# A change to a kernel

A Trainium2 kernel in raw Bass. Each change is traced through the code before it is run; then its result is given, and at the end why.

## The inputs

From the reference program:

~~~python
kernel_name = 'mk_recurrent_d2_jaxref_r8_e2d2df'
~~~

The reference program's inputs, by name, type and shape:

~~~text
L0_attn_x: float32 [2, 2048, 128]
L0_attn_Wq: float32 [128, 128]
L0_attn_bq: float32 [128]
L0_attn_Wk: float32 [128, 128]
L0_attn_bk: float32 [128]
L0_attn_Wv: float32 [128, 128]
L0_attn_bv: float32 [128]
L0_attn_Wo: float32 [128, 128]
L0_attn_bo: float32 [128]
L0_attn_rw: float32 [16, 8, 64]
L0_ffn_Wg: float32 [128, 8]
L0_ffn_W1: float32 [8, 128, 256]
L0_ffn_b1: float32 [8, 256]
L0_ffn_W2: float32 [8, 256, 128]
L0_ffn_b2: float32 [8, 128]
L1_attn_rope_cos: float32 [508, 4]
L1_attn_rope_sin: float32 [508, 4]
L1_attn_wq: float32 [128, 128]
L1_attn_wk: float32 [128, 128]
L1_attn_wv: float32 [128, 128]
L1_attn_wo: float32 [128, 128]
L1_attn_q_norm_w: float32 [8]
L1_attn_k_norm_w: float32 [8]
L1_ffn_Wg: float32 [128, 8]
L1_ffn_bg: float32 [8]
L1_ffn_W1: float32 [8, 128, 512]
L1_ffn_W2: float32 [8, 512, 128]
~~~

## The kernel

This version passes the check below. Parts that the changes do not touch are left out, as marked.

~~~python
from contextlib import ExitStack
import concourse.bass as bass
from concourse import mybir
F32 = mybir.dt.float32
BF16 = mybir.dt.bfloat16
ALU = mybir.AluOpType
ACT = mybir.ActivationFunctionType
X_AXIS = mybir.AxisListType.X
P = 128
BATCH, SEQ, D = 2, 2048, 128
TOK = BATCH * SEQ
TILES = TOK // P
CHUNK = 512
CHUNKS = TOK // CHUNK
TPC = CHUNK // P
HEADS = 16
DK = D // HEADS
PAIRS = HEADS // 2
# ... lines 19 to 22 left out
PARTS = 3
GROUPS = 4
GT = TILES // GROUPS
# ... lines 26 to 33 left out
HEAD_ROWS = 64
# ... lines 35 to 38 left out
def bc(ap, shape):
    return ap.to_broadcast(shape)
def stage_semaphores(k, ctx, stage, again=False):
    nc, taken = k.nc, []
    if not again:
        return lambda name: k.whole.enter_context(nc.semaphore(stage + name))
    def clear(failed, *_):
        if failed:
            return
        with nc.Block() as block:
            @block.gpsimd
            def _(pool):
                for semaphore in taken:
                    pool.sem_clear(semaphore)
    def sem(name):
        taken.append(ctx.enter_context(nc.semaphore(stage + name)))
        return taken[-1]
    ctx.push(clear)
    return sem
def constants(k, pool):
    cleared = k.cleared
    for ap, value in k.clear:
        pool.memset(ap, value).then_inc(k.rw_cleared, 1)
    pool.memset(k.ident[:, :], 0.0).then_inc(cleared, 1)
    pool.memset(k.identb[:, :], 0.0).then_inc(cleared, 1)
    pool.memset(k.ones[:, :], 1.0)
    pool.memset(k.before[:, :], 1.0).then_inc(cleared, 1)
    pool.memset(k.zeros[:, :], 0.0).then_inc(k.zeros_ready, 1)
    pool.iota(k.number[:, :], [[1, SLOT_TILES0]], base=0, channel_multiplier=0, allow_small_or_imprecise_dtypes=True)
# ... lines 68 to 74 stand in the diff
    for m in (k.ident, k.identb):
        pool.affine_select(out=m[:, :], in_=m[:, :], compare_op=ALU.not_equal, fill=1.0, base=0,
                           pattern=[[-1, P]], channel_multiplier=1).then_inc(cleared, 1)
    n += 2
    pool.wait_ge(cleared, n)
    pool.memset(k.pair_mask[0:FEAT, 0:DK], 1.0).then_inc(cleared, 1)
    pool.wait_ge(cleared, n + 1)
    pool.memset(k.pair_mask[FEAT:P, DK:2 * DK], 1.0).then_inc(cleared, 1)
# ... lines 83 to 89 stand in the diff
    with ExitStack() as ctx:
        sem = stage_semaphores(k, ctx, f"{tag}_")
        xc = ctx.enter_context(nc.sbuf_tensor(f"{tag}_centred", [P, TILES, D], F32))
        sq = rows if rows is not None else ctx.enter_context(nc.sbuf_tensor(f"{tag}_squares", [P, TILES, D], F32))
        st = ctx.enter_context(nc.sbuf_tensor(f"{tag}_stats", [P, 5, TILES], F32))
        total, mean, var, root, rstd = (st[:, i, :] for i in range(5))
        summed, centred, squared, varred, rooted, scaled, normed, turned, evacuated = (
            sem(n) for n in ("summed", "centred", "squared", "varred", "rooted", "scaled", "normed",
                             "turned", "evacuated"))
        block = ctx.enter_context(nc.Block())
        def tiles(g):
            return slice(g * GT, (g + 1) * GT)
        if load is not None:
            @block.sync
            def _(sp):
                if x_dram is not None:
                    k.load_gate(sp)
                    x_tiles = x_dram.rearrange("b (t p) d -> p (b t) d", p=P)
                    for g in range(GROUPS):
                        sp.dma_start(x[:, tiles(g), :], x_tiles[:, tiles(g), :]).then_inc(k.x_in[g], 16)
                load(sp)
# ... lines 111 to 134 left out
        def _(pool):
            if x_dram is not None:
                constants(k, pool)
            for g in range(GROUPS):
                pool.wait_ge(scaled, g + 1)
                nc.gpsimd.tensor_tensor(sq[:, tiles(g), :], xc[:, tiles(g), :],
                                        bc(rstd[:, tiles(g)].unsqueeze(2), [P, GT, D]), ALU.mult).then_inc(normed, 1)
# ... lines 142 to 160 left out
        def _(pe):
            if x_dram is not None:
                pe.wait_ge(k.cleared, k.identities_cleared)
            for g in range(GROUPS):
                pe.wait_ge(normed, g + 1)
                for c in (2 * g, 2 * g + 1):
                    if c >= 7:
                        pe.wait_ge(evacuated, c - 6)
                    for t in range(TPC):
                        mm = nc.tensor.transpose(bank[:, 1 + c % 7, t * P:(t + 1) * P], sq[:, c * TPC + t, :], k.ident[:, :])
# ... lines 171 to 178 left out
def keys_and_routing(k, w, r0, rows, sorted_dram, qT, num_w, den_w, corrections):
    nc = k.nc
    xnT, bank = k.xnT, k.bank
    with ExitStack() as ctx:
        sem = stage_semaphores(k, ctx, "kr_", again=True)
        sb = lambda name, shape, dt=F32: ctx.enter_context(nc.sbuf_tensor(f"kr_{name}", shape, dt))
        RING = 2
# ... lines 186 to 197 left out
        tiles = sb("tiles", [P, 3, EXPERTS])
        past = sb("past", [P, SLOT_TILES0, EXPERTS])
        at = sb("at", [P, SLOT_TILES0])
        one = sb("one", [P, TILES])
        (cleared, q_ready, k_ready, v_ready, q_out, k_out, v_out, feat_ready, feat_out, kv_done, kv_taken, kvT_ready,
         weights_out, sums_ready, sums_out, stepped, exp_ready, exped, hot_ready, counted, slot_ready) = (
            sem(n) for n in ("cleared", "q_ready", "k_ready", "v_ready", "q_out", "k_out", "v_out", "feat_ready",
                             "feat_out", "kv_done", "kv_taken", "kvT_ready", "weights_out", "sums_ready", "sums_out",
                             "stepped", "exp_ready", "exped", "hot_ready", "counted", "slot_ready"))
        scattered = k.whole.enter_context(nc.semaphore("kr_scattered"))
        block = ctx.enter_context(nc.Block())
        COUNT_BANK, P_BANK, F_BANK, KV_BANK = 0, 1, 3, 7
        U = TILES // 2
        U_BATCH = U // BATCH
# ... lines 212 to 214 left out
        def _(sp):
            k.load_late_weights(sp)
        @block.gpsimd
        def _(pool):
            pool.memset(v[:, :, :, 2 * DK + 1:32], 0.0).then_inc(cleared, 1)
            pool.memset(v[:, :, :, 2 * DK:2 * DK + 1], 1.0).then_inc(cleared, 1)
            pool.memset(eps[:, :], EPS).then_inc(cleared, 1)
            pool.memset(num_w[:, :, :, :], 0.0).then_inc(cleared, 1)
            pool.memset(den_w[:, :, :, :], 0.0).then_inc(cleared, 1)
            pool.wait_ge(k.zeros0_stored, 16 * ZERO_STORES)
            for i in range(2):
                pool.wait_ge(slot_ready, i + 1)
                for t in range(TILES):
                    pool.indirect_dma_start(sorted_dram, bass.IndirectOffsetOnAxis(ap=r0.slot[i][:, t:t + 1], axis=0),
                                            rows[:, t, :], None).then_inc(scattered, 16)
            pool.wait_ge(scattered, 16 * 2 * TILES)
        @block.tensor
        def _(pe):
            k.wait_weights(pe)
            def project(n):
                at = n * CHUNK
                x_in = xnT[:, at:at + CHUNK]
                if n:
                    pe.wait_ge(k_out, n)
                nc.tensor.matmul(bank[:, P_BANK + 3 * n % 2, :], w.Wq[:, :], x_in, start=True, stop=True).then_inc(q_ready, 1)
                if n:
                    pe.wait_ge(v_out, n)
                nc.tensor.matmul(bank[:, P_BANK + (3 * n + 1) % 2, :], w.Wk[:, :], x_in, start=True, stop=True).then_inc(k_ready, 1)
                pe.wait_ge(q_out, n + 1)
                for t in range(TPC):
                    mm = nc.tensor.matmul(bank[:, P_BANK + (3 * n + 2) % 2, t * P:(t + 1) * P], xnT[:, at + t * P:at + (t + 1) * P],
                                          w.Wv[:, :], start=True, stop=True)
                mm.then_inc(v_ready, 1)
# ... lines 248 to 466 left out
def sorted_pairs_of_experts(k, WB, r0, sorted_dram, made_dram):
    nc = k.nc
    bank = k.bank
    R = 3
    HB = HIDDEN0 // P
    FROM = (0, 4, 12, 24, 36, 48, 60, 68, SLOT_TILES0)
    NG = len(FROM) - 1
    NT = SLOT_TILES0 // TPC
    TR = 3
    with ExitStack() as ctx:
        sem = stage_semaphores(k, ctx, "ep_", again=True)
        sb = lambda name, shape, dt=F32: ctx.enter_context(nc.sbuf_tensor(f"ep_{name}", shape, dt))
# ... lines 479 to 485 left out
        block = ctx.enter_context(nc.Block())
        H_BANK, Y_BANK, T_BANK = 0, 3, 6
# ... lines 488 to 491 left out
        def _(sp):
            for g in range(NG):
                sp.dma_start(group(g), dram_tiles(sorted_dram, g)).then_inc(x_in[g], 16)
            for g in range(NG):
                sp.wait_ge(y_out, FROM[g + 1])
                sp.dma_start(dram_tiles(made_dram, g), group(g)).then_inc(made_stored, 16)
            sp.wait_ge(made_stored, 16 * NG)
# ... lines 499 to 579 left out
def queries_and_gate(k, w, r0, made_dram, qT, num_w, den_w, corrections, y):
    nc = k.nc
    bank = k.bank
    with ExitStack() as ctx:
        sem = stage_semaphores(k, ctx, "qg_", again=True)
        sb = lambda name, shape, dt=F32: ctx.enter_context(nc.sbuf_tensor(f"qg_{name}", shape, dt))
        RING = 2
# ... lines 587 to 589 left out
        product = sb("product", [P, 2, CHUNK])
        gathered = [k.whole.enter_context(nc.semaphore(f"qg_gathered{n}")) for n in range(CHUNKS)]
        (feat_ready, feat_out, sums_ready, den_out, inverted, out_ready, s_ready, s_out, scaled, summed, gate_ready, gated, added) = (
            sem(n) for n in ("feat_ready", "feat_out", "sums_ready", "den_out", "inverted", "out_ready", "s_ready", "s_out",
                             "scaled", "summed", "gate_ready", "gated", "added"))
        block = ctx.enter_context(nc.Block())
        F_BANK, N_BANK, D_BANK, S_BANK = 0, 4, 6, 7
        @block.gpsimd
        def _(pool):
            for t in range(TILES):
                for i in range(2):
                    pool.indirect_dma_start(y[i][:, t, :], None, made_dram,
                                            bass.IndirectOffsetOnAxis(ap=r0.slot[i][:, t:t + 1], axis=0)).then_inc(gathered[t // TPC], 16)
# ... lines 603 to 626 left out
            def project(n):
                pe.wait_ge(out_ready, n + 1)
                if n:
                    pe.wait_ge(s_out, n)
                for t in range(TPC):
                    mm = nc.tensor.matmul(bank[:, S_BANK, t * P:(t + 1) * P], outT[:, n % 2, t * P:(t + 1) * P], w.Wo[:, :],
                                          start=True, stop=True)
                mm.then_inc(s_ready, 1)
# ... lines 635 to 665 left out
            def gate(n):
                act.wait_ge(summed, (n + 1) * TPC)
                at = y[0][:, n * TPC:(n + 1) * TPC, :]
                nc.scalar.activation(at, at, ACT.Silu).then_inc(gate_ready, 1)
# ... lines 670 to 723 left out
    to = (k.queries, k.keys)[i][pair % 2]
    b, p = divmod(pair, PAIRS)
    for h in range(2):
        of = slice(2 * DK * p + DK * h, 2 * DK * p + DK * (h + 1))
# ... lines 728 to 733 left out
def route_and_operands(k, w, bg, rows, r, sorted_dram, slots_of, U, V):
    nc = k.nc
    bank, xnT = k.bank, k.xnT
    TG = 2
    COLS = TG * P
    NG = TOK // COLS
    GB = SEQ // COLS
    ROPED = TPC // TG
    R = 2
    QK = 2 * D
    with ExitStack() as ctx:
        sem = stage_semaphores(k, ctx, "ro_")
        sb = lambda name, shape, dt=F32: ctx.enter_context(nc.sbuf_tensor(f"ro_{name}", shape, dt))
# ... lines 747 to 752 left out
        tiles = sb("tiles", [P, 3, EXPERTS])
        past = sb("past", [P, SLOT_TILES, EXPERTS])
        at = sb("at", [P, SLOT_TILES])
        one = sb("one", [P, TILES])
# ... lines 757 to 773 left out
        block = ctx.enter_context(nc.Block())
        wide = [P, TILES, EXPERTS]
        NW = TILES * EXPERTS
        SUM_BANK, COUNT_BANK = 6, 7
        V_BANK, T_BANK = 2, 6
# ... lines 779 to 786 left out
        def _(sp):
            sp.wait_ge(scattered, 16 * TILES)
            for i, (a, b) in enumerate(SLOT_GROUPS):
                sp.dma_start(slots_of(a, b), sorted_dram[a * P:b * P, :].rearrange("(j p) d -> p j d", p=P)).then_inc(k.slots_in[i], 16)
        @block.gpsimd
        def _(pool):
            pool.wait_ge(k.zeros_stored, 16 * 8)
            pool.wait_ge(slot_ready, 1)
            for t in range(TILES):
                pool.indirect_dma_start(sorted_dram, bass.IndirectOffsetOnAxis(ap=r.slot[:, t:t + 1], axis=0),
                                        rows[:, t, :], None).then_inc(scattered, 16)
# ... lines 798 to 800 left out
            def project(g):
                if g >= 2:
                    pe.wait_ge(scaled, g - 1)
                    pe.wait_ge(v_out, g - 1)
                for t in range(TG):
                    at = g * COLS + t * P
                    nc.tensor.matmul(bank[:, first_bank(g) + t, 0:QK], xnT[:, at:at + P], w.wqkv[:, 0:QK], start=True, stop=True)
                    mm = nc.tensor.matmul(bank[:, first_bank(g) + V_BANK, t * P:(t + 1) * P], xnT[:, at:at + P], w.wqkv[:, QK:3 * D],
                                          start=True, stop=True)
                mm.then_inc(projected, 1)
# ... lines 811 to 881 left out
        def _(dve):
# ... lines 883 to 987 left out
            def remainder(g):
# ... lines 989 to 993 left out
                else:
                    for i in range(2):
                        ins = nc.vector.scalar_tensor_tensor(rest[:, g % R, i], turned_bank(g)[:, i], of_row[:, i:i + 1], of_part(g, 0)[:, i],
# ... lines 997 to 1012 left out
def sorted_experts(k, tag, W1, W2, r, made_dram, slots_of, slotsT, U):
    nc = k.nc
    bank = k.bank
    HB = r.hidden // P
    R = 3
    with ExitStack() as ctx:
        sem = stage_semaphores(k, ctx, f"{tag}_")
        sb = lambda name, shape, dt=F32: ctx.enter_context(nc.sbuf_tensor(f"{tag}_{name}", shape, dt))
# ... lines 1021 to 1026 left out
        block = ctx.enter_context(nc.Block())
        H_BANK, Y_BANK, T_BANK = 0, R, 2 * R
        T_BANKS = 8 - T_BANK
# ... lines 1030 to 1035 left out
        def _(sp):
            sp.wait_ge(rows_ready, 4)
            for pair in range(2):
                for i in range(2):
                    load_rows(k, sp, U, pair, i, (k.q_loaded, k.k_loaded)[i][pair])
            for a, b in SLOT_GROUPS:
                sp.wait_ge(y_out, b)
                sp.dma_start(made_dram[a * P:b * P, :].rearrange("(j p) d -> p j d", p=P), slots_of(a, b)).then_inc(k.made_stored, 16)
            sp.wait_ge(k.made_stored, 16 * len(SLOT_GROUPS))
        @block.tensor
        def _(pe):
            def turn(n):
# ... lines 1048 to 1051 left out
                for j in in_turn(n):
                    at = j % TPC * P
                    mm = nc.tensor.transpose(bank[:, T_BANK + n % T_BANKS, at:at + P], slot(j), k.ident[:, :])
                mm.then_inc(x_turned, 1)
            def hidden(j):
# ... lines 1057 to 1062 left out
                for i in range(HB):
                    mm = nc.tensor.matmul(bank[:, H_BANK + u, i * P:(i + 1) * P], w1[:, u, i * P:(i + 1) * P],
                                          slotsT[:, at:at + P], start=True, stop=True)
                mm.then_inc(h_ready, 1)
            def made(j):
# ... lines 1068 to 1072 left out
                for i in range(HB):
                    mm = nc.tensor.matmul(bank[:, Y_BANK + u, 0:D], hT[:, u, i * P:(i + 1) * P], w2[:, u, i * D:(i + 1) * D],
# ... lines 1075 to 1086 left out
        def _(pool):
            for par in range(2):
                pool.memset(k.queries[par][:, :], 0.0).then_inc(rows_cleared, 1)
                pool.memset(k.keys[par][:, :], 0.0).then_inc(rows_cleared, 1)
                pool.memset(k.values[par][:, :, :, DK + 1:32], 0.0).then_inc(rows_cleared, 1)
                pool.memset(k.values[par][:, :, :, DK:DK + 1], 1.0).then_inc(rows_cleared, 1)
            pool.wait_ge(rows_cleared, 8)
            for par in range(2):
                pool.memset(k.keys[par][SHIFT:SHIFT + PARTS, :], 1.0).then_inc(rows_ready, 1)
                pool.memset(k.keys[par][HEAD_ROWS + SHIFT:HEAD_ROWS + SHIFT + PARTS, :], 1.0).then_inc(rows_ready, 1)
        @block.vector
        def _(dve):
            dve.wait_ge(k.experts_in, 32)
            for j in range(SLOT_TILES):
                u = j % R
                at = dve.value_load(r.weight_at[0:1, j:j + 1], min_val=0, max_val=(EXPERTS - 1) * r.hidden)
                if j >= R:
                    dve.wait_ge(y_ready, j - R + 1)
                nc.vector.tensor_copy(w1[:, u, :], W1[:, bass.ds(at, r.hidden)]).then_inc(w1_ready, 1)
                nc.vector.tensor_copy(w2[:, u, :], W2[:, bass.ds(at, HB * D)]).then_inc(w2_ready, 1)
# ... lines 1107 to 1133 left out
def invert_sums(k, dve, pair):
    dve.wait_ge(k.sums_in[pair % 2], 16 * (SEQ // CHUNK) * (pair // 2 + 1))
    if pair >= 2:
        dve.wait_ge(k.inv_stored[pair % 2], 16 * (pair // 2))
    k.nc.vector.reciprocal(k.inverses[:, pair % 2, :], k.sums[:, pair % 2, :]).then_inc(k.inv_ready, 1)
def store_inverses(k, sp, inverses_dram, pair):
    sp.wait_ge(k.inv_ready, pair + 1)
    sp.dma_start(inverses_dram[pair].rearrange("c h (a i) -> (c h a) i", i=32), k.inverses[:, pair % 2, :]).then_inc(k.inv_stored[pair % 2], 16)
def load_inverses(k, sp, inverses_dram, scale_rows, pair):
    b, p = divmod(pair, PAIRS)
# ... lines 1144 to 1150 stand in the diff
    QC = SEQ // CHUNK
    NPAIRS = BATCH * PAIRS
    NCHUNKS = NPAIRS * QC
    S = 2 * NK
    WIDE = 2
    PER_TILE = QC // WIDE
    UNITS = 2 * TPC * PER_TILE
    HALF = CHUNK // 2
    R = 3
    MR = 4 // WIDE
    S_BANK, M_BANK, O_BANK = 0, 3, 7
    PR = 16
    G = 4
    AHEAD = 24
# ... lines 1165 to 1171 stand in the diff
        queries, keys, values = k.queries, k.keys, k.values
        probs = k.shared[:, :].rearrange("p (n t) -> p n t", n=PR)
        tops = sb("tops", [P, 2, 2 * TPC, PER_TILE])
        neg = sb("neg", [P, 2 * TPC])
        left = sb("left", [P, 2, 2 * TPC])
# ... lines 1177 to 1186 stand in the diff
        q_loaded, k_loaded = k.q_loaded, k.k_loaded
        later_keys = [sem(f"later_keys{par}") for par in range(2)]
        block = ctx.enter_context(nc.Block())
        head_of = lambda s: s // 2 % 2
        keys_of = lambda s: s // G * 2 + s % 2
        maximum_of = lambda a: (1 - head_of(a), a // (2 * QC), a // G * 2 % QC + a % 2)
        head_rows = lambda h: slice(h * HEAD_ROWS, (h + 1) * HEAD_ROWS)
# ... lines 1194 to 1199 stand in the diff
                pair, c = divmod(m, QC)
                sp.wait_ge(shift_ready, m + 1)
                if m >= 2:
# ... lines 1203 to 1205 left out
                for i in range(PARTS):
                    sp.dma_start(queries[pair % 2][SHIFT + i:P:HEAD_ROWS, c * CHUNK:(c + 1) * CHUNK].rearrange("h (t p) -> h t p", t=TPC),
                                 shiftT[2 * TPC * i:2 * TPC * (i + 1), m % 2, :]).then_inc(shift_in[m % 2], 16)
            def place_sums(n):
                pair, c = divmod(n, QC)
                b, p = divmod(pair, PAIRS)
                sp.wait_ge(sums_out, n + 1)
                if pair >= 2 and c == 0:
                    sp.wait_ge(inv_ready, pair - 1)
                for j in range(4):
                    q, h = divmod(j, 2)
                    to = 2 * DK * p + DK * h
                    at = b * SEQ + c * CHUNK + q * HALF
                    sp.dma_start(attnT[to:to + DK, at:at + HALF], sumsT[32 * j:32 * j + DK, n % SR, :]).then_inc(attn_in[b][n % 2], 16)
                sp.dma_start(k.sums[32 * c:32 * c + 32, pair % 2, :],
                             sumsT[DK:P:32, n % SR, :].rearrange("j (a i) -> j a i", a=8)).then_inc(sums_in[pair % 2], 16)
            place_shifts(0)
            for n in range(NCHUNKS):
                pair, c = divmod(n, QC)
                if n + 1 < NCHUNKS:
                    place_shifts(n + 1)
# ... lines 1227 to 1242 stand in the diff
            def before_copy():
                pool.sem_inc(copy_allowed, 1)
            def load(pair):
                before_copy()
                for h in range(2):
                    at = pair * 2 * DK + h * DK
                    nc.gpsimd.tensor_copy(values[pair % 2][:, :, h, 0:DK], V[:, :, at:at + DK]).then_inc(v_loaded, 1)
            def parts(m):
# ... lines 1251 to 1253 left out
                of = lambda i: shift[:, 0:2 * PARTS * TPC].rearrange("p (i h t) -> p i h t", h=2, i=PARTS)[:, i]
# ... lines 1255 to 1257 left out
                nc.gpsimd.tensor_copy(of(0), src).then_inc(shift_step, 1)
                pool.wait_ge(shift_step, 4 * m + 1)
                nc.gpsimd.tensor_tensor(rest[0], src, of(0), ALU.subtract).then_inc(shift_step, 1)
                pool.wait_ge(shift_step, 4 * m + 2)
                before_copy()
                nc.gpsimd.tensor_copy(of(1), rest[0]).then_inc(shift_step, 1)
                pool.wait_ge(shift_step, 4 * m + 3)
                nc.gpsimd.tensor_tensor(rest[1], rest[0], of(1), ALU.subtract).then_inc(shift_step, 1)
# ... lines 1266 to 1271 stand in the diff
            for n in range(NCHUNKS):
                pair, c = divmod(n, QC)
                if n + 1 < NCHUNKS:
                    parts(n + 1)
                if c == 0 and pair + 1 < NPAIRS:
                    if pair:
                        pool.wait_ge(p_used, n * S // G)
# ... lines 1279 to 1294 stand in the diff
            def free_bank(n, s):
                if n * S + s >= R:
                    pe.wait_ge(p_ready, n * S + s - R + 1)
            def maximum(m, a):
                pair, c = divmod(m, QC)
# ... lines 1300 to 1307 left out
                if a % WIDE == 0 and u >= MR:
                    pe.wait_ge(m_out, u - MR + 1)
                rows = head_rows(h)
                at = (c * TPC + qt) * P
                mm = nc.tensor.matmul(bank[:, unit_bank(u) + a % WIDE, :], queries[pair % 2][rows, at:at + P],
# ... lines 1313 to 1315 left out
            def score(n, s):
# ... lines 1317 to 1322 left out
                nc.tensor.matmul(bank[:, bank_of(n, s), :], keys[pair % 2][rows, at:at + P],
                                 queries[pair % 2][rows, c * CHUNK:(c + 1) * CHUNK], start=True, stop=True).then_inc(s_ready, 1)
            def weigh(n, g, half):
                pair, c = divmod(n, QC)
                if g == 0 and half == 0:
                    if c == 0:
                        pe.wait_ge(v_loaded, 2 * (pair + 1))
                    if n:
                        pe.wait_ge(sums_out, n)
                pe.wait_ge(p_ready, n * S + G * g + 3 + half)
                kt = 2 * g + half
                for j in range(4):
                    q, h = divmod(j, 2)
                    s = G * g + 2 * h + half
                    mm = nc.tensor.matmul(bank[32 * j:32 * j + 32, O_BANK, 0:HALF], values[pair % 2][:, kt, h, :],
                                          probs[:, s % PR, q * HALF:(q + 1) * HALF], start=(kt == 0), stop=(kt == NK - 1),
# ... lines 1339 to 1344 stand in the diff
                maximum(1, a)
                if a >= AHEAD - FIRST_SCORES:
                    score(0, a - (AHEAD - FIRST_SCORES))
            for n in range(NCHUNKS):
                last = n == NCHUNKS - 1
                ahead = (n + 1) * S + AHEAD
                for s in range(FIRST_SCORES, S if last else S + FIRST_SCORES):
                    score(n + s // S, s % S)
                    if ahead < NCHUNKS * S:
                        maximum(*divmod(ahead, S))
                        ahead += 1
                    g = s // G - 1
                    if s % G == 1 and g:
                        weigh(n, g, 0)
                    if s % G == 3:
# ... lines 1360 to 1367 stand in the diff
                act.wait_ge(s_ready, n * S + s + 1)
                groups = n * (S // G) + s // G + 1 - PR // G
# ... lines 1370 to 1378 stand in the diff
                nc.scalar.activation(sumsT[:, n % SR, :], bank[:, O_BANK, 0:HALF], ACT.Copy).then_inc(sums_out, 1)
            for n in range(NCHUNKS):
                for s in range(S):
# ... lines 1382 to 1387 stand in the diff
            def negate(m):
                if m:
                    dve.wait_ge(shift_ready, m)
                dve.wait_ge(m_out, (m + 1) * UNITS)
                nc.vector.tensor_reduce(neg[:, :], tops[:, m % 2], X_AXIS, ALU.max, negate=True).then_inc(neg_ready, 1)
            for m in range(NCHUNKS):
                for u in range(UNITS):
                    h, qt, kb = maximum_of(u * WIDE)
                    at = unit_bank(m * UNITS + u)
                    dve.wait_ge(m_ready, m * UNITS + u + 1)
                    nc.vector.tensor_reduce(tops[:, m % 2, h * TPC + qt, kb // WIDE:kb // WIDE + 1],
# ... lines 1399 to 1469 stand in the diff
            return ctx.enter_context(nc.sbuf_tensor(name, shape, dt))
        k, w = Core(), Core()
        k.nc = nc
        k.whole = whole
        k.bank = whole.enter_context(nc.psum_tensor("bank", [P, 8, CHUNK], F32))
        k.x = sb(whole, "x", [P, TILES, D])
        k.xnT = sb(whole, "xnT", [P, TOK])
        k.ident = sb(whole, "ident", [P, P])
# ... lines 1478 to 1483 stand in the diff
        w.norm_w = sb(whole, "norm_w", [P, 2, DK])
        w.cos = sb(whole, "cos", [P, TPC, DK // 2])
        w.sin = sb(whole, "sin", [P, TPC, DK // 2])
# ... lines 1487 to 1490 left out
        g_rows = sb(whole, "g_rows", [P, TILES, D])
        k.before = sb(whole, "before", [P, P])
# ... lines 1493 to 1498 left out
        k.stored = whole.enter_context(nc.semaphore("out_stored"))
# ... lines 1500 to 1506 left out
        r.gathered = [whole.enter_context(nc.semaphore(f"gathered{g}")) for g in range(GROUPS)]
        def gather(pool, t):
# ... lines 1509 to 1511 left out
        r.gate = sb(whole, "gate1", [P, TILES])
# ... lines 1513 to 1517 left out
        first = ExitStack()
        w.Wq, w.Wk, w.Wv = (sb(first, n, [P, D]) for n in ("Wq", "Wk", "Wv"))
        w.Wo = sb(first, "Wo", [P, D])
        w.rw = sb(first, "rw", [P, HEADS * FEAT])
# ... lines 1522 to 1531 left out
        r0.gate = [sb(first, f"pair_gate{i}", [P, TILES]) for i in range(2)]
        r0.weight_at = sb(first, "pair_weight_at", [P, SLOT_TILES0], mybir.dt.int32)
        column = lambda v: v.rearrange("(p o) -> p o", o=1)
        spread = lambda v: v.rearrange("(o n) -> o n", o=1).partition_broadcast(P)
# ... lines 1536 to 1542 left out
        late_loads = [(of_expert[:, :, 0:hidden0], a["L0_ffn_W1"].rearrange("e d h -> d e h")),
                      (of_expert[:, :, b1_at:b2_at], a["L0_ffn_b1T"].rearrange("p (e b) -> p e b", b=blocks)),
                      (of_expert[:, :, b2_at:], a["L0_ffn_b2"].partition_broadcast(P))]
        late_loads += [(of_expert[:, :, w2_at + i * D:w2_at + (i + 1) * D], a["L0_ffn_W2"][:, i * P:(i + 1) * P, :].rearrange("e p d -> p e d"))
                       for i in range(blocks)]
        late_loads += [(w.Wg1[:, :], a["L1_ffn_Wg"]), (w.bg1[:, :], spread(a["L1_ffn_bg"])),
# ... lines 1549 to 1554 stand in the diff
                           (table[:, 1:TPC, :], a[name][P - lead:ROPE, :].rearrange("(t p) f -> p t f", p=P))]
        def load_gate(sp):
            sp.dma_start(Wg0[:, :], a["L0_ffn_Wg"]).then_inc(k.gate_in, 16)
        k.load_gate = load_gate
        def load_weights(sp):
            sp.wait_ge(k.rw_cleared, len(k.clear))
            for to, of in early_loads:
                sp.dma_start(to, of).then_inc(early, 16)
# ... lines 1563 to 1569 left out
        def load_late_weights(sp):
            for to, of in late_loads:
                sp.dma_start(to, of).then_inc(late, 16)
        k.load_weights = load_weights
# ... lines 1574 to 1580 stand in the diff
        normalise(k, "ln0", Wg0, lambda pe: pe.wait_ge(k.gate_in, 16), rows=g_rows, load=k.load_weights, x_dram=a["L0_attn_x"])
        keys_and_routing(k, w, r0, g_rows, sorted0_dram, qT, num_w, den_w, corrections)
        sorted_pairs_of_experts(k, WB, r0, sorted0_dram, made0_dram)
        queries_and_gate(k, w, r0, made0_dram, qT, num_w, den_w, corrections, [g_rows, y1])
        first.close()
        k.shared = sb(whole, "experts_then_probs", [P, EXPERTS * hidden1 + n1 * D])
        W11 = k.shared[:, 0:EXPERTS * hidden1]
# ... lines 1588 to 1592 left out
        normalise(k, "ln1", w.Wg1, k.wait_late, rows=g_rows, load=load_experts)
        U = sb(whole, "operand_parts", [P, 2, PARTS, TOK], BF16)
        V = sb(whole, "attention_values", [P, SEQ // P, BATCH * D])
# ... lines 1596 to 1598 left out
        k.q_loaded, k.k_loaded = ([whole.enter_context(nc.semaphore(f"{n}_loaded{par}")) for par in range(2)] for n in ("q", "k"))
# ... lines 1600 to 1603 left out
        sorted_experts(k, "ffn1", W11, W21, r, made_dram, slots_of, k.xnT, U)
        scale_rows = U[:, 0, 0:2, :].rearrange("p a t -> p (a t)").bitcast(F32)
        inverses_dram = nc.dram_tensor("inverses_of_sums", (BATCH * PAIRS, SEQ // 256, 2, 256), F32).ap()
        k.sums = sb(whole, "sums", [P, 2, 32])
        k.inverses = sb(whole, "inverses", [P, 2, 32])
        k.attn_in = [[whole.enter_context(nc.semaphore(f"attn_in{b}{par}")) for par in range(2)] for b in range(BATCH)]
        k.sums_in, k.inv_stored, k.scales_in = ([whole.enter_context(nc.semaphore(f"{n}{par}")) for par in range(2)]
# ... lines 1611 to 1618 stand in the diff
    import concourse.bacc as _bacc
    from concourse import mybir as _mybir
    from concourse.bass_utils import run_bass_kernel_spmd as _run
# ... lines 1622 to 1632 left out
    out = nc.dram_tensor("out_dram", (BATCH, SEQ, D), F32, kind="ExternalOutput").ap()
# ... lines 1634 to 1636 left out
~~~

## The check

Each version is built for the chip and then run in the instruction-level simulator with its race detector on. The run must end, and the outputs must be finite and agree with the reference within bounds. A version can fail by a data race, a semaphore race, a deadlock, NaN or inf, wrong values, a read of memory that it has not written, or a refusal by the build. The simulator fills memory that was never written with NaN and refuses most reads of bytes that still belong to an earlier tile.

## Change 1, to the kernel above

~~~diff
--- before.py
+++ after.py
@@ -68,7 +68,8 @@
     pool.iota(k.tile_start[:, :], [[P, TILES]], base=0, channel_multiplier=0, allow_small_or_imprecise_dtypes=True)
     pool.memset(k.pair_mask[:, :], 0.0).then_inc(cleared, 1)
     pool.memset(k.weight_rank[:, :], 0.0).then_inc(cleared, 1)
-    n = 5
+    pool.memset(k.spread_sums[:, :], 0.0).then_inc(cleared, 1)
+    n = 6
     pool.wait_ge(cleared, n)
     pool.affine_select(out=k.before[:, :], in_=k.before[:, :], compare_op=ALU.is_ge, fill=0.0, base=-1,
                        pattern=[[1, P]], channel_multiplier=-1)
@@ -83,7 +84,11 @@
     pool.wait_ge(cleared, n + 2)
     for e in range(EXPERTS):
         pool.memset(k.weight_rank[:, e:e + 1], float(EXPERTS - e))
-    k.identities_cleared = n + 2
+    for j in range(4):
+        of = k.spread_sums[:, 32 * j:32 * j + 32]
+        pool.affine_select(out=of, in_=of, compare_op=ALU.not_equal, fill=1.0, base=-32 * j - DK,
+                           pattern=[[0, 32]], channel_multiplier=1).then_inc(cleared, 1)
+    k.identities_cleared = n + 6
 def normalise(k, tag, Wg, wait_gate, rows=None, load=None, x_dram=None):
     nc = k.nc
     x, xnT, bank = k.x, k.xnT, k.bank
@@ -1144,7 +1149,7 @@
     for h in range(2):
         to = 2 * DK * p + DK * h
         sp.dma_start(scale_rows[to:to + DK, b * SEQ:(b + 1) * SEQ].rearrange("e (c t) -> e c t", t=256), inverses_dram[pair, :, h, :].partition_broadcast(DK)).then_inc(k.scales_in[b], 16)
-def softmax_attention(k, U, V, attnT, scale_rows, inverses_dram, gather):
+def softmax_attention(k, w, U, V, attnT, scale_rows, inverses_dram, gather, g_rows, r, out_dram):
     nc = k.nc
     bank = k.bank
     NK = SEQ // P
@@ -1165,7 +1170,11 @@
     FIRST_SCORES = G
     COPY_AT = 4
     SR = 2 * QC
-    GATHERED = TILES // (2 * QC)
+    GATHERED = TILES // (4 * QC)
+    GATHER_FROM, GATE_FROM = QC, 6 * QC
+    LAST = NCHUNKS - QC
+    ROWS = 2 * DK * (PAIRS - 1)
+    SCALES = ((LAST - 3, range(0, 4)), (LAST - 2, range(4, 8)), (LAST - 1, range(8, 11)), (LAST, range(11, 14)))
     with ExitStack() as ctx:
         sem = stage_semaphores(k, ctx, "at_")
         sb = lambda name, shape, dt=F32: ctx.enter_context(nc.sbuf_tensor(f"at_{name}", shape, dt))
@@ -1177,10 +1186,17 @@
         shift = sb("shift", [P, P], BF16)
         shiftT = sb("shiftT", [P, 2, P], BF16)
         sumsT = sb("sumsT", [P, SR, HALF])
+        tanh = sb("tanh", [P, 2, CHUNK])
+        inv = sb("inv", [P, HALF])
+        last_rows = sb("last_rows", [P, QC, HALF])
+        product = sb("product", [P, 2, CHUNK])
         (cleared, copy_allowed, v_loaded, m_ready, m_out, neg_ready, shift_step, shift_ready, s_ready,
          p_ready, p_used, sums_out) = (
             sem(n) for n in ("cleared", "copy_allowed", "v_loaded", "m_ready", "m_out", "neg_ready", "shift_step", "shift_ready",
                              "s_ready", "p_ready", "p_used", "sums_out"))
+        gate_scaled, gate_tanh, gate_step, gate_done, spread, inverted, last_scaled, projected, gated, added = (
+            sem(n) for n in ("gate_scaled", "gate_tanh", "gate_step", "gate_done", "spread", "inverted", "last_scaled", "projected",
+                             "gated", "added"))
         shift_in, turned = ([sem(f"{n}{par}") for par in range(2)] for n in ("shift_in", "turned"))
         attn_in, sums_in, inv_ready = k.attn_in, k.sums_in, k.inv_ready
         attn_until = lambda n: 16 * 4 * (n % (NCHUNKS // BATCH) // 2 + 1)
@@ -1194,6 +1210,9 @@
         unit_bank = lambda u: M_BANK + u % MR * WIDE
         bank_of = lambda n, s: S_BANK + (n * S + s) % R
         shifts_until = lambda m: 16 * PARTS * (m // 2 + 1)
+        flat = lambda a, n: a[:, n * TPC:(n + 1) * TPC, :].rearrange("p t d -> p (t d)")
+        project_bank = lambda i: M_BANK + (i if i < QC else (3, 0, 1, 2)[i - QC])
+        spread_bank = lambda c: M_BANK + c if c < QC - 1 else S_BANK
         @block.sync
         def _(sp):
             def place_shifts(m):
@@ -1227,16 +1246,27 @@
                 if c == 0 and 1 <= pair < NPAIRS - 1:
                     sp.wait_ge(p_used, n * S // G)
                     load_rows(k, sp, U, pair + 1, 0, q_loaded[(pair + 1) % 2])
-                place_sums(n)
-                if c == 2 and pair:
+                if n < LAST:
+                    place_sums(n)
+                if c == 1 and pair:
                     store_inverses(k, sp, inverses_dram, pair - 1)
-                if n == (NPAIRS - 1) * QC:
+                if n == SCALES[0][0]:
                     for par in range(2):
                         sp.wait_ge(q_loaded[par], 16 * LOADS[0] * NPAIRS // 2)
                         sp.wait_ge(later_keys[par], 16 * LOADS[1] * (NPAIRS // 2 - 1))
                         sp.wait_ge(k.inv_stored[par], 16 * (NPAIRS // 2 - 1))
-                    for done in range(NPAIRS - 2):
-                        load_inverses(k, sp, inverses_dram, scale_rows, done)
+                for at, pairs in SCALES:
+                    if n == at:
+                        for done in pairs:
+                            load_inverses(k, sp, inverses_dram, scale_rows, done)
+                if n == LAST + 1:
+                    sp.wait_ge(k.inv_stored[0], 16 * NPAIRS // 2)
+                    load_inverses(k, sp, inverses_dram, scale_rows, NPAIRS - 2)
+            out_tiles = out_dram.rearrange("b (t p) d -> p (b t) d", p=P)
+            for i in range(BATCH * QC):
+                sp.wait_ge(added, i + 1)
+                sp.dma_start(out_tiles[:, i * TPC:(i + 1) * TPC, :], k.x[:, i * TPC:(i + 1) * TPC, :]).then_inc(k.stored, 16)
+            sp.wait_ge(k.stored, 16 * BATCH * QC)
         @block.gpsimd
         def _(pool):
             pool.memset(shift[:, :], 0.0).then_inc(cleared, 1)
@@ -1266,6 +1296,15 @@
                 pool.wait_ge(shift_step, 4 * m + 4)
                 before_copy()
                 nc.gpsimd.tensor_copy(of(2), rest[1]).then_inc(shift_ready, 1)
+            def scaltanh(g):
+                pool.wait_ge(r.gathered[g * TPC // GT], 16 * GT)
+                at = g_rows[:, g * TPC:(g + 1) * TPC, :]
+                nc.gpsimd.tensor_tensor(at, at, bc(r.gate[:, g * TPC:(g + 1) * TPC].unsqueeze(2), [P, TPC, D]), ALU.mult).then_inc(gate_scaled, 1)
+            def finish_gate(g):
+                pool.wait_ge(gate_tanh, g + 1)
+                nc.gpsimd.tensor_scalar(tanh[:, g % 2, :], tanh[:, g % 2, :], 0.5, 0.5, ALU.mult, ALU.add).then_inc(gate_step, 1)
+                pool.wait_ge(gate_step, g + 1)
+                nc.gpsimd.tensor_tensor(flat(g_rows, g), flat(g_rows, g), tanh[:, g % 2, :], ALU.mult).then_inc(gate_done, 1)
             pool.wait_ge(cleared, 1)
             load(0)
             parts(0)
@@ -1279,16 +1318,27 @@
                     load(pair + 1)
                     if 1 <= pair < NPAIRS - 1:
                         load_rows(k, pool, U, pair + 1, 1, later_keys[(pair + 1) % 2])
-                if pair >= NPAIRS - 2:
-                    first = (n - (NPAIRS - 2) * QC) * GATHERED
+                if GATHER_FROM <= n < GATHER_FROM + 4 * QC:
+                    first = (n - GATHER_FROM) * GATHERED
                     for t in range(first, first + GATHERED):
                         gather(pool, t)
+                if GATE_FROM <= n < GATE_FROM + BATCH * QC:
+                    scaltanh(n - GATE_FROM)
+                if GATE_FROM < n <= GATE_FROM + BATCH * QC:
+                    finish_gate(n - GATE_FROM - 1)
+                if n == LAST:
+                    for par in range(2):
+                        pool.wait_ge(attn_in[0][par], 16 * 4 * PAIRS * QC // 2)
+                    pool.wait_ge(k.scales_in[0], 16 * 2 * PAIRS)
+                    for i in range(QC):
+                        of = slice(i * CHUNK, (i + 1) * CHUNK)
+                        nc.gpsimd.tensor_tensor(attnT[:, of], attnT[:, of], scale_rows[:, of], ALU.mult).then_inc(k.attn_scaled, 1)
             for par in range(2):
-                pool.wait_ge(attn_in[0][par], 16 * 4 * PAIRS * QC // 2)
-            pool.wait_ge(k.scales_in[0], 16 * 2 * PAIRS)
-            for c in range(QC):
-                of = slice(c * CHUNK, (c + 1) * CHUNK)
-                nc.gpsimd.tensor_tensor(attnT[:, of], attnT[:, of], scale_rows[:, of], ALU.mult).then_inc(k.attn_scaled, 1)
+                pool.wait_ge(attn_in[1][par], 16 * 4 * (PAIRS - 1) * QC // 2)
+            pool.wait_ge(k.scales_in[1], 16 * 2 * (PAIRS - 1))
+            for i in range(QC, 2 * QC):
+                of = slice(i * CHUNK, (i + 1) * CHUNK)
+                nc.gpsimd.tensor_tensor(attnT[0:ROWS, of], attnT[0:ROWS, of], scale_rows[0:ROWS, of], ALU.mult).then_inc(k.attn_scaled, 1)
         @block.tensor
         def _(pe):
             pe.wait_ge(cleared, 1)
@@ -1339,6 +1389,33 @@
                                           tile_position=(0, 32 * j), skip_group_check=True)
                 if half == 1:
                     mm.then_inc(p_used, 1)
+            def project(i):
+                c = i - QC
+                pe.wait_ge(k.attn_scaled, i + 1)
+                if c < 0:
+                    pe.wait_ge(m_out, NCHUNKS * UNITS)
+                else:
+                    pe.wait_ge(gated, QC)
+                    pe.wait_ge(last_scaled, c + 1)
+                for t in range(TPC):
+                    at = i * CHUNK + t * P
+                    to = bank[:, project_bank(i), t * P:(t + 1) * P]
+                    if c < 0:
+                        mm = nc.tensor.matmul(to, attnT[:, at:at + P], w.woT[:, :], start=True, stop=True)
+                    else:
+                        q = t // 2 * HEAD_ROWS
+                        nc.tensor.matmul(to, attnT[0:ROWS, at:at + P], w.woT[0:ROWS, :], start=True, stop=False)
+                        mm = nc.tensor.matmul(to, last_rows[q:q + HEAD_ROWS, c, t % 2 * P:(t % 2 + 1) * P], w.wo_last[q:q + HEAD_ROWS, :],
+                                              start=False, stop=True)
+                mm.then_inc(projected, 1)
+            def spread_sums(c):
+                n = LAST + c
+                pe.wait_ge(sums_out, n + 1)
+                pe.wait_ge(gated, min(c + 1, QC))
+                nc.tensor.matmul(bank[:, spread_bank(c), 0:HALF], k.spread_sums[:, :], sumsT[:, n % SR, :], start=True, stop=True).then_inc(spread, 1)
+            ending = {(NCHUNKS - 2, 18 + 4 * i): (project, i) for i in range(QC)}
+            ending.update({(NCHUNKS - 1, 6 + 2 * c): (spread_sums, c) for c in range(QC - 1)})
+            ending.update({(NCHUNKS - 1, 16 + 5 * c): (project, QC + c) for c in range(QC - 1)})
             for a in range(S):
                 maximum(0, a)
             for a in range(AHEAD):
@@ -1360,8 +1437,13 @@
                         if g == 0:
                             weigh(n, g, 0)
                         weigh(n, g, 1)
+                    if (n, s) in ending:
+                        act_on, i = ending[n, s]
+                        act_on(i)
             for half in range(2):
                 weigh(n, S // G - 1, half)
+            spread_sums(QC - 1)
+            project(2 * QC - 1)
         @block.scalar
         def _(act):
             def exponential(n, s):
@@ -1370,9 +1452,14 @@
                 if s % G == 0 and groups > 0:
                     act.wait_ge(p_used, groups)
                 nc.scalar.activation(probs[:, s % PR, :], bank[:, bank_of(n, s), :], ACT.Exp).then_inc(p_ready, 1)
+            def gate(g):
+                act.wait_ge(gate_scaled, g + 1)
+                if g >= 2:
+                    act.wait_ge(gate_done, g - 1)
+                nc.scalar.activation(tanh[:, g % 2, :], flat(g_rows, g), ACT.Tanh, scale=0.5).then_inc(gate_tanh, 1)
             def take_sums(n):
                 act.wait_ge(p_used, (n + 1) * (S // G))
-                if n >= 2:
+                if 2 <= n < LAST + 2:
                     act.wait_ge(attn_in[(n - 2) // (NCHUNKS // BATCH)][n % 2], attn_until(n - 2))
                 if n >= SR:
                     act.wait_ge(inv_ready, (n - SR) // QC + 1)
@@ -1382,6 +1469,8 @@
                     exponential(n, s)
                     if s == COPY_AT - 1 and n:
                         take_sums(n - 1)
+                    if s == S // 2 and GATE_FROM < n <= GATE_FROM + BATCH * QC:
+                        gate(n - GATE_FROM - 1)
             take_sums(n)
         @block.vector
         def _(dve):
@@ -1399,71 +1488,33 @@
                                             bank[:, at:at + WIDE, :].rearrange("p b n -> p (b n)"), X_AXIS, ALU.max).then_inc(m_out, 1)
                     if u == 0 and m:
                         negate(m - 1)
-                    if u == 1 and m >= 3 + QC and (m - 3) % QC == 0:
-                        invert_sums(k, dve, (m - 3) // QC - 1)
+                    if u == UNITS // 2 and m >= 2 + QC and (m - 2) % QC == 0:
+                        invert_sums(k, dve, (m - 2) // QC - 1)
             negate(m)
-def finish(k, w, attnT, scale_rows, inverses_dram, g_rows, r, out_dram):
-    nc = k.nc
-    bank = k.bank
-    GB = SEQ // CHUNK
-    NG = BATCH * GB
-    NPAIRS = BATCH * PAIRS
-    R = 8
-    with ExitStack() as ctx:
-        sem = stage_semaphores(k, ctx, "fin_")
-        product = k.shared[:, 0:4 * CHUNK].rearrange("p (n t) -> p n t", n=4)
-        g_ready, projected, gated, added = (sem(n) for n in ("g_ready", "projected", "gated", "added"))
-        block = ctx.enter_context(nc.Block())
-        out_tiles = out_dram.rearrange("b (t p) d -> p (b t) d", p=P)
-        tiles = lambda n: range(n * TPC, (n + 1) * TPC)
-        @block.tensor
-        def _(pe):
-            for n in range(NG):
-                pe.wait_ge(k.attn_scaled, n + 1)
-                for t in range(TPC):
-                    at = n * CHUNK + t * P
-                    mm = nc.tensor.matmul(bank[:, n % R, t * P:(t + 1) * P], attnT[:, at:at + P], w.woT[:, :], start=True, stop=True)
-                mm.then_inc(projected, 1)
-        @block.gpsimd
-        def _(pool):
-            for par in range(2):
-                pool.wait_ge(k.attn_in[1][par], 16 * 4 * PAIRS * GB // 2)
-            pool.wait_ge(k.scales_in[1], 16 * 2 * PAIRS)
-            for n in range(GB, NG):
-                of = slice(n * CHUNK, (n + 1) * CHUNK)
-                nc.gpsimd.tensor_tensor(attnT[:, of], attnT[:, of], scale_rows[:, of], ALU.mult).then_inc(k.attn_scaled, 1)
-        @block.scalar
-        def _(act):
-            for n in range(NG):
-                if n % 2 == 0:
-                    act.wait_ge(r.gathered[n * TPC // GT], 16 * GT)
-                for t in tiles(n):
-                    ins = nc.scalar.activation(g_rows[:, t, :], g_rows[:, t, :], ACT.Silu, scale=r.gate[:, t:t + 1])
-                ins.then_inc(g_ready, 1)
-        @block.vector
-        def _(dve):
-            flat = lambda a, n: a[:, n * TPC:(n + 1) * TPC, :].rearrange("p t d -> p (t d)")
-            for n in range(NG):
-                if n == 1:
-                    invert_sums(k, dve, NPAIRS - 1)
-                dve.wait_ge(projected, n + 1)
-                dve.wait_ge(g_ready, n + 1)
-                if n >= 4:
-                    dve.wait_ge(added, n - 3)
-                nc.vector.tensor_tensor(product[:, n % 4, :], bank[:, n % R, :], flat(g_rows, n), ALU.mult).then_inc(gated, 1)
-                dve.wait_ge(gated, n + 1)
-                nc.vector.tensor_tensor(flat(k.x, n), flat(k.x, n), product[:, n % 4, :], ALU.add).then_inc(added, 1)
-        @block.sync
-        def _(sp):
-            store_inverses(k, sp, inverses_dram, NPAIRS - 1)
-            for par in range(2):
-                sp.wait_ge(k.inv_stored[par], 16 * NPAIRS // 2)
-            for pair in range(NPAIRS - 2, NPAIRS):
-                load_inverses(k, sp, inverses_dram, scale_rows, pair)
-            for n in range(NG):
-                sp.wait_ge(added, n + 1)
-                sp.dma_start(out_tiles[:, n * TPC:(n + 1) * TPC, :], k.x[:, n * TPC:(n + 1) * TPC, :]).then_inc(k.stored, 16)
-            sp.wait_ge(k.stored, 16 * NG)
+            def scale_last(c):
+                dve.wait_ge(spread, c + 1)
+                if c:
+                    dve.wait_ge(last_scaled, c)
+                nc.vector.reciprocal(inv[:, :], bank[:, spread_bank(c), 0:HALF]).then_inc(inverted, 1)
+                dve.wait_ge(inverted, c + 1)
+                nc.vector.tensor_tensor(last_rows[:, c, :], sumsT[:, (LAST + c) % SR, :], inv[:, :], ALU.mult).then_inc(last_scaled, 1)
+            def final(i):
+                dve.wait_ge(gate_done, i + 1)
+                dve.wait_ge(projected, i + 1)
+                if i >= 2:
+                    dve.wait_ge(added, i - 1)
+                nc.vector.tensor_tensor(product[:, i % 2, :], bank[:, project_bank(i), :], flat(g_rows, i), ALU.mult).then_inc(gated, 1)
+                dve.wait_ge(gated, i + 1)
+                nc.vector.tensor_tensor(flat(k.x, i), flat(k.x, i), product[:, i % 2, :], ALU.add).then_inc(added, 1)
+            for i in range(QC):
+                final(i)
+            for c in range(QC - 1):
+                scale_last(c)
+                if c:
+                    final(QC + c - 1)
+            final(2 * QC - 2)
+            scale_last(QC - 1)
+            final(2 * QC - 1)
 def build(nc, a, out):
     with ExitStack() as whole:
         def sb(ctx, name, shape, dt=F32):
@@ -1478,6 +1529,8 @@
         k.identb = sb(whole, "identb", [P, P], BF16)
         k.ones = sb(whole, "ones", [P, P])
         k.pair_mask = sb(whole, "pair_mask", [P, 2 * DK])
+        k.spread_sums = sb(whole, "spread_sums", [P, P])
+        w.wo_last = sb(whole, "wo_last", [P, D])
         k.weight_rank = sb(whole, "weight_rank", [P, EXPERTS])
         w.wqkv = sb(whole, "wqkv", [P, 3 * D])
         w.woT = sb(whole, "woT", [P, D])
@@ -1549,6 +1602,7 @@
                        (w.wqkv[:, 0:D], a["L1_attn_wqT"]), (w.wqkv[:, D:2 * D], a["L1_attn_wkT"]),
                        (w.wqkv[:, 2 * D:3 * D], a["L1_attn_wvT"]), (w.woT[:, :], a["L1_attn_woT"]),
                        (w.norm_w[:, 0, :], spread(a["L1_attn_q_norm_w"])), (w.norm_w[:, 1, :], spread(a["L1_attn_k_norm_w"]))]
+        late_loads += [(w.wo_last[32 * j:32 * j + DK, :], a["L1_attn_woT"][D - 2 * DK + j % 2 * DK:D - DK + j % 2 * DK, :]) for j in range(4)]
         lead = TPC * P - ROPE
         for table, name in ((w.cos, "L1_attn_rope_cos"), (w.sin, "L1_attn_rope_sin")):
             late_loads += [(table[lead:P, 0, :], a[name][0:P - lead, :]),
@@ -1574,7 +1628,7 @@
         k.load_late_weights = load_late_weights
         k.wait_weights = lambda eng: eng.wait_ge(early, 16 * len(early_loads))
         k.wait_late = lambda eng: eng.wait_ge(late, 16 * len(late_loads))
-        k.clear = [(w.rw[:, :], 0.0), (w.cos[:, :, :], 1.0), (w.sin[:, :, :], 0.0)]
+        k.clear = [(w.wo_last[:, :], 0.0), (w.rw[:, :], 0.0), (w.cos[:, :, :], 1.0), (w.sin[:, :, :], 0.0)]
         k.cleared = whole.enter_context(nc.semaphore("constants_cleared"))
         k.rw_cleared = whole.enter_context(nc.semaphore("weights_cleared"))
         k.x_in = [whole.enter_context(nc.semaphore(f"x_in{g}")) for g in range(GROUPS)]
@@ -1611,8 +1665,7 @@
                                                 for n in ("sums_in", "inv_stored", "scales_in"))
         k.inv_ready = whole.enter_context(nc.semaphore("inv_ready"))
         k.attn_scaled = whole.enter_context(nc.semaphore("attn_scaled"))
-        softmax_attention(k, U, V, k.xnT, scale_rows, inverses_dram, gather)
-        finish(k, w, k.xnT, scale_rows, inverses_dram, g_rows, r, out)
+        softmax_attention(k, w, U, V, k.xnT, scale_rows, inverses_dram, gather, g_rows, r, out)
 _TURNED = {"L1_attn_wq": "L1_attn_wqT", "L1_attn_wk": "L1_attn_wkT", "L1_attn_wv": "L1_attn_wvT", "L1_attn_wo": "L1_attn_woT"}
 def kernel(**inputs):
     import numpy as _np
~~~

### Trace

1. Hunks, in diff order.
- `constants`: memset of `k.spread_sums`, `n = 6`, four `affine_select`s, `identities_cleared = n + 6`.
- `softmax_attention`: new arguments; `GATHERED` 2, `GATHER_FROM` 4, `GATE_FROM` 24, `LAST` 60, `ROWS` 112, `SCALES`; buffers `tanh`, `inv`, `last_rows`, `product`; ten semaphores; lambdas for banks.
- SP: `place_sums` only for n < 60, inverse stores at c == 1, spread-out loads, output stores.
- Pool: gathers at n 4..19, gating, `attnT` scaling in two halves.
- PE: `project`, `spread_sums`, `ending`.
- ACT: `gate`, shorter `attn_in` wait.
- DVE: earlier `invert_sums`, `scale_last`, `final`. `finish` removed.
- `build`: `spread_sums`, `wo_last`, four late loads, one more `k.clear` entry.

2. Constants. Incrementing memsets before the wait: ident, identb, before, pair_mask, weight_rank, spread_sums = 6. Two identity selects give 8, two pair_mask memsets 10, four new selects 14. After `n += 2`, n = 8 and n + 6 = 14, so the count agrees. Each select has value p - 32j - 8, so 1.0 lands at partition 32j+8 in columns 32j..32j+31. The memset is ordered by `pool.wait_ge(cleared, n)`.

3. `wo_last`. Is it cleared before it is loaded? It is in `k.clear`, and SP waits `rw_cleared, len(k.clear)` before the early loads; the late loads follow on SP. Source rows are 112:120 for even j and 120:128 for odd, shape [8,128]. `wait_late` uses `len(late_loads)`, and this list is extended before it.

4. Mathematics of the last pair. O_BANK rows are 32j + dk, with the sum at 32j+8 and zeros in 9..31 (values zeroed there). `spread_sums.T @ sumsT` gives the sum of block j on all its 32 rows, so `inv` is finite everywhere. For t, q = t//2: partitions 64q..64q+63 hold both heads. `wo_last` is nonzero only on 64q+0..7 and 64q+32..39, matching heads 0 and 1. Row 32j+8 of `last_rows` is about 1 but meets a zero. The other 112 rows come from `attnT[0:112]`. Columns t%2*P within HALF match.

5. Two matmuls in one group use rows 0..111 and then 64q..64q+63. The PSUM page of the Trainium skill warns about different row tiles in one bank at once. Here every 64-row matmul has a 112-row matmul on either side within a chunk; that one needs all row groups, so the 64-row tiles never run beside each other. Start clears the bank's bits, but earlier t columns are already complete and are not added to again. That closes it.

6. Inverses. `invert_sums` now runs at m = 4p+6, u = 8: m = 6 gives pair 0, m = 58 gives 13, m = 62 gives 14. Can DVE block PE in a circle? PE issues that maximum at index (4p+6)*32+16 = (n+1)*32+20+s, so n = 4p+4, s = 28. The sums of chunk 4p+3 are copied by ACT after exponential (4p+4, 3), whose score and weighs precede s = 28. SP's `place_shifts(4p+4)` needs parts from negate(4p+4), at DVE m = 4p+5. No circle.

7. SP stores pair-1 at n = 4*pair+1. At n = 57 pair 13 is stored, then `inv_stored` >= 112 on both parities: pairs 0..13 give seven each. q loads for pair 15 were issued at n = 56, and `q_loaded` is waited for before `scale_rows` overwrites U. Pair 14 is stored at n = 61, `inv_stored[0]` then reaches 128, equal to the wait.

8. Scaling. `scales_in[0]` 256 = 8 pairs × 2 × 16, issued at SP n = 57 and 58. Pool waits for it at n = 60, after `parts(61)`; SP up to 58 needs nothing later from Pool. `attn_in[0]` 1024 = 16 chunks × 64. For batch 1: 28 chunks, 14 per parity, 896 = 16*4*7*4//2; `scales_in[1]` 224 = 7 × 32. These are full totals, so early engine completions of another DMA cannot satisfy them.

9. `sumsT` slots. Take_sums(62) and (63) drop the `attn_in` wait. They overwrite chunks 54 and 55. The waits at n = 56 and 57 cover their attn DMAs, and `inv_ready` >= (54//4)+1 = 14 covers their `k.sums` DMAs. SP no longer reads chunks 60..63.

10. Gating. g = 0: Pool scales at n = 24 after `gathered[0]` 128; tiles 0..7 were gathered at n 4..7. ACT runs tanh at (25, 16); Pool finishes at n = 25. x·g·(0.5·tanh(xg/2)+0.5) is Silu. The tanh slot for g waits `gate_done` g-1, so finish(g-2) is complete. g = 7 ends at n = 32. Pool blocking at n = 25 until ACT (25,16) delays `parts(27)`, which is needed by scores after (26,31). The in-place chain has `gate_step`. The body of `gather` is left out.

11. PSUM banks. project(0..3) use 3..6 after `m_out` 1024; the last maximum is issued at (62, 11), and project(0) at (62, 18). spread(0,1,2) use 3,4,5 after gated 1,2,3. spread(3) uses bank 0: its last score is index 2046, and the final weigh waited p_ready 2048. project(4..7) use 6,3,4,5: gated 4 frees bank 6; last_scaled 2,3,4 prove spreads 0,1,2 were read.

12. Deadlock at the end. DVE order: final 0..3, scale 0, scale 1, final 4, scale 2, final 5, final 6, scale 3, final 7. PE order: project 0..3, spread 0..2, project 4 (last_scaled 1), 5 (2), 6 (3), spread 3, project 7 (4). Each need precedes its blocker: scale 2 follows final 4, which needs only project 4. spread(2) needs sums_out 63, made by ACT after exponential (63,3), whose score is issued at (62,35). All `ending` keys lie in 4..35 for n = 62 and 4..31 for n = 63.

13. DVE hazards. `inv` reuse waits last_scaled c; reads wait inverted. `product` slot waits added i-1. SP stores after `added`, 8 × 16 in all. The removed `finish` also held `gathered`, `inv_stored` and the pair 15 inversion; the first two have replacements and pair 15 no longer uses that path.

14. Space and semaphores. Attention grows by 4096+1024+4096+4096+1024 = 14336 bytes per partition; earlier stages grow 1 KiB. Visible large buffers in attention (x, xnT, g_rows 48 KiB; U 48; V 16; probs 32; operands about 24; sumsT 8) sum near 176 KiB, leaving room for this below about 208 KiB; a full total cannot be formed. Semaphores grow by six net; that total is not visible either.

15. No fault follows from the printed lines. The riskiest access is spread and projection reuse of banks 3..6 and 0, closed by `pe.wait_ge(gated, min(c + 1, QC))`, `pe.wait_ge(last_scaled, c + 1)` and the p_ready 2048 wait. What remains is resource totals and builder rules not visible. A pass is forecast.

Verdict before the run: it passes the check (chance of passing: 83 in 100).

### Result

The version failed with a data race.

~~~text
PsumBankConflict: PSUM bank conflict (core 0): PE WRITE(bank) and the earlier PE WRITE(bank) both use PSUM bank 6, partitions 0-31, and nothing orders them: the earlier instruction is PE instruction #9826 and engine PE is only synchronized with PE instructions through #9811. PSUM collision: two Tensor Engine matmuls from different row tiles (stationary operands at SBUF partitions 0 and 64, tiling mode 64x128) write the same PSUM bank quadrant (partitions 0-127 and 0-127) without ordering. The PE array runs different row tiles of one tiling mode concurrently; on trn2 this is NRT error 1004 (PSUM_COLLISION) at 4 or more fp32 columns per matmul and silently wrong sums at 1-2 columns.
Prior Instruction I-22802 :  PE Matmult out=[dt.float32@bank_set+3200:[[4096, 128], [1, 128]]] in=[dt.float32@wo_last_set:[[128, 64], [1, 128]], dt.float32@at_last_rows_set+128:[[1024, 64], [1, 128]]] start_tensor_calc=False stop_tensor_calc=True tile_size=(64, 128) tile_position=(0, 0) 
Current Instruction I-22804 :  PE Matmult out=[dt.float32@bank_set+3328:[[4096, 128], [1, 128]]] in=[dt.float32@wo_last_set+8192:[[128, 64], [1, 128]], dt.float32@at_last_rows_set+65536:[[1024, 64], [1, 128]]] start_tensor_calc=False stop_tensor_calc=True tile_size=(64, 128) tile_position=(64, 0) 
~~~

## Trying a fix

Step 5 found the hazard and dismissed it wrongly. I-22802 is the `last_rows` matmul of t = 1 (q = 0, offset 128, tile position (0, 0)); I-22804 is that of t = 2 (q = 64, tile position (64, 0)). Both write bank 6. The check credits the 112-row matmul between them with no synchronisation: the message has PE synchronised only through #9811, before #9826. A completion wait where q changes supplies it, at all four values of c, without another buffer.

~~~diff
--- before.py
+++ after.py
@@ -1199,4 +1199,5 @@
                              "gated", "added"))
         shift_in, turned = ([sem(f"{n}{par}") for par in range(2)] for n in ("shift_in", "turned"))
+        half_projected = sem("half_projected")
         attn_in, sums_in, inv_ready = k.attn_in, k.sums_in, k.inv_ready
         attn_until = lambda n: 16 * 4 * (n % (NCHUNKS // BATCH) // 2 + 1)
@@ -1405,7 +1406,11 @@
                     else:
                         q = t // 2 * HEAD_ROWS
+                        if t == TPC // 2:
+                            pe.wait_ge(half_projected, c + 1)
                         nc.tensor.matmul(to, attnT[0:ROWS, at:at + P], w.woT[0:ROWS, :], start=True, stop=False)
                         mm = nc.tensor.matmul(to, last_rows[q:q + HEAD_ROWS, c, t % 2 * P:(t % 2 + 1) * P], w.wo_last[q:q + HEAD_ROWS, :],
                                               start=False, stop=True)
+                        if t == TPC // 2 - 1:
+                            mm.then_inc(half_projected, 1)
                 mm.then_inc(projected, 1)
             def spread_sums(c):
~~~

The t = 1 matmul raises `half_projected` once per c, and PE waits for c + 1 before t = 2, so both row-0 writes complete before the first row-64 write. The increment precedes its wait in PE order and depends on nothing later, so no circle arises. Only t = 3 raises `projected`, so its count stands. The risks are one more semaphore against an unseen total and a later fault in the ending that this one hid. Chance of passing: 80 in 100.

The patched version passed the check.

The run confirms that a completion wait between t = 1 and t = 2 satisfies the check; the patched version was not run on a chip. The patch cures the fault: the writes of the second row tile now start only after those of the first have ended. PE now waits at that point, once in each of four `project` calls, and the rest of the change stands. No other printed place needs the same mend.

## Why change 1 failed

The deciding rule is in the message and on the PSUM page of the Trainium skill: matmuls of different row tiles of one tiling mode may not write one bank and quadrant at once, and software has to order them. Before the change, `finish` multiplied `attnT[:, at:at + P]` by `w.woT[:, :]` over all 128 rows, so within `finish` no bank was written from two row tiles. A wait for the first tile's completion keeps the 64-row slices and orders them. By the message, a true overlap on the chip is error 1004 at 4 or more columns and silently wrong sums at 1-2. Whether the intervening 112-row matmul prevents that overlap on a chip was not run.

The trace in hindsight. Step 5 met the right lines and closed them wrongly: "that one needs all row groups, so the 64-row tiles never run beside each other". Its count is also slightly off: the 64-row matmul for t = 3 has no 112-row matmul after it within its chunk. The step quoted the warning about row tiles and then put an argument about the array in the place of a semaphore wait.

The printed code was enough. `q` goes 0, 0, 64, 64 over t while `project_bank(i)` stays fixed, and the loop holds no `wait_ge`. The same transition stands in each of `project(4)` to `project(7)`, and the patched version orders it in all four. Step 11 checked bank reuse between calls but not between row tiles inside one call. Step 15 repeated the error: a fault does follow from the printed lines, and the waits it names close only the reuse between calls.

To carry over, when a change slices the contraction rows of matmuls so that they fall in different row tiles of one tiling mode (here starting at partitions 0 and 64; 32 and 96 are possible starts too), check that no two of them from different row tiles write one PSUM bank quadrant without a wait or an explicit drain between them; do not count an interleaved PE matmul as that ordering.
